# A change to a kernel

A Trainium2 kernel in Tile for eight cores. Each change is traced through the code before it is run; then its result is given, and at the end why.

## The inputs

From the reference program:

~~~python
kernel_name = 'mk_adaln_d1_jaxref_r8_be7687'
~~~

The reference program's inputs, by name, type and shape, before any split over the cores:

~~~text
L0_attn_out: bfloat16 [16, 512, 128]
L0_attn_W_write: bfloat16 [128, 128]
L0_attn_W_read: bfloat16 [128, 128]
L0_attn_decay: bfloat16 [2]
L0_attn_log_alpha: bfloat16 [2]
L0_ffn_router_w: bfloat16 [8, 128]
L0_ffn_w1: bfloat16 [8, 256, 128]
L0_ffn_b1: bfloat16 [8, 256]
L0_ffn_w2: bfloat16 [8, 128, 256]
L0_ffn_b2: bfloat16 [8, 128]
L0_c: bfloat16 [16, 128]
L0_wmod: bfloat16 [128, 768]
~~~

## The kernel

This version passes the check below.

~~~python
import concourse.bass as bass
from concourse import mybir
from concourse.libnrt import PhysicalAddress, logical_to_physical_core_id
from concourse.replica_groups import get_dma_mask_from_physical
ALL = ("core_a", "core_b", "hbm")
BF = mybir.dt.bfloat16
F32 = mybir.dt.float32
ACT = mybir.ActivationFunctionType
ALU = mybir.AluOpType
POOL = mybir.EngineType.Pool
SP = mybir.EngineType.SP
def input_shard_spec():
    return {
        "L0_attn_out": (ALL, None, None),
        "L0_c": (ALL, None),
    }
def _chip(arm):
    base = arm.logical - arm.logical % 8
    phys = [logical_to_physical_core_id(base + r, arm.node_id_4) for r in range(8)]
    return arm.logical % 8, phys
def kernel(tc, ins, outs):
    nc = tc.nc
    out = outs[0]
    x_d = ins["L0_attn_out"]
    groups = [list(range(8))]
    V, A, G_, T = nc.vector, nc.scalar, nc.gpsimd, nc.tensor
    with (
        tc.sbuf_pool(name="const", bufs=1) as cp,
        tc.sbuf_pool(name="work", bufs=2) as wp,
        tc.sbuf_pool(name="hmp", bufs=8) as hp,
        tc.sbuf_pool(name="hsp", bufs=4) as hsp,
        tc.psum_pool(name="acc", bufs=1) as accp,
        tc.psum_pool(name="big", bufs=2) as pp,
        tc.psum_pool(name="mmp", bufs=4) as mp,
        tc.tile_pool(name="dr", bufs=1, space=bass.MemoryType.DRAM) as dp,
    ):
        recv = [dp.tile([7, n, 128], BF, name=f"recv{i}") for i, n in enumerate((512, 256, 256))]
        osb = cp.tile([128, 8, 128], BF, name="osb")
        def ps(name, dt=F32, n=512):
            return pp.tile([128, n], dt, name=name, tag="big")
        def pm(name, dt=F32, n=512):
            return mp.tile([128, n], dt, name=name, tag="mm")
        x = [cp.tile([128, 4, 128], BF, name=f"x{b}") for b in range(2)]
        cst = cp.tile([2, 128], BF, name="cst")
        rwst = cp.tile([8, 128], BF, name="rwst")
        b2st = cp.tile([128, 128], BF, name="b2st")
        b1st = cp.tile([8, 256], BF, name="b1st")
        dec = cp.tile([128, 2], BF, name="dec")
        lal = cp.tile([128, 2], BF, name="lal")
        wmod = cp.tile([128, 768], BF, name="wmod")
        wwr = cp.tile([128, 128], BF, name="wwr")
        wrd = cp.tile([128, 128], BF, name="wrd")
        w1n = cp.tile([128, 8, 2, 128], BF, name="w1n")
        w2n = cp.tile([128, 8, 256], BF, name="w2n")
        w1v = ins["L0_ffn_w1"][:, :, :].rearrange("e (p c) d -> p e c d", c=2)
        w2v = ins["L0_ffn_w2"][:, :, :].rearrange("e h f -> h e f")
        sched = tc.manual_schedule()
        sched.__enter__()
        A.dma_start(out=dec[:], in_=ins["L0_attn_decay"][:].partition_broadcast(128))
        A.dma_start(out=wrd[:], in_=ins["L0_attn_W_read"][:, :])
        A.preload_act_table_set("natural_log_exp_and_others")
        for j in (0, 2):
            nc.sync.dma_start(out=x[0][:, j : j + 2, :], in_=x_d[0, 128 * j : 128 * j + 256, :].rearrange("(j p) d -> p j d", p=128))
        nc.sync.dma_start(out=wmod[:], in_=ins["L0_wmod"][:, :])
        nc.sync.dma_start(out=wwr[:], in_=ins["L0_attn_W_write"][:, :])
        nc.sync.dma_start(out=x[1][:], in_=x_d[1, :, :].rearrange("(j p) d -> p j d", p=128))
        for q in range(2):
            nc.sync.dma_start(out=w1n[:, 4 * q : 4 * q + 4, :, :], in_=w1v[:, 4 * q : 4 * q + 4, :, :])
        for q in range(2):
            nc.sync.dma_start(out=w2n[:, 4 * q : 4 * q + 4, :], in_=w2v[:, 4 * q : 4 * q + 4, :])
        zt = cp.tile([128, 512], BF, name="zt")
        V.memset(zt[:], 0.0)
        ident = cp.tile([128, 128], BF, name="ident")
        V.memset(ident[:], 1.0)
        epsc = cp.tile([128, 1], F32, name="epsc")
        V.memset(epsc[:], 1e-5)
        mhalf = cp.tile([128, 4], F32, name="mhalf")
        V.memset(mhalf[:], -0.5)
        hT = cp.tile([128, 2, 514], BF, name="hT")
        V.memset(hT[:, :, 0:2], 0.0)
        wrT = cp.tile([128, 2, 128], BF, name="wrT")
        V.memset(wrT[:], 0.0)
        V.memset(b2st[:], 0.0)
        upad = [cp.tile([128, 4, 128], BF, name=f"u{b}") for b in range(2)]
        for b in range(2):
            V.memset(upad[b][:], 0.0)
        ones = cp.tile([128, 128], BF, name="ones")
        V.memset(ones[:], 1.0)
        G_.dma_start(out=cst[:], in_=ins["L0_c"][:, :])
        G_.dma_start(out=lal[:], in_=ins["L0_attn_log_alpha"][:].partition_broadcast(128))
        G_.affine_select(out=ident[:], in_=ident[:], compare_op=ALU.is_equal, fill=0.0, base=0,
                         pattern=[[-1, 128]], channel_multiplier=1)
        diff = cp.tile([128, 128], F32, name="diff")
        G_.iota(diff[:], pattern=[[1, 128]], base=-1, channel_multiplier=-1, allow_small_or_imprecise_dtypes=True)
        kcol = cp.tile([128, 1], F32, name="kcol")
        G_.iota(kcol[:], pattern=[[0, 1]], base=127, channel_multiplier=-1, allow_small_or_imprecise_dtypes=True)
        ramp = cp.tile([128, 384], F32, name="ramp")
        G_.iota(ramp[:], pattern=[[1, 384]], base=0, channel_multiplier=0, allow_small_or_imprecise_dtypes=True)
        with tc.collective(replica_groups=groups, shared_outs=[t[:] for t in recv], sems=3) as cc:
            def warm(k, n=512):
                t = pm("warm")
                for _ in range(k):
                    T.matmul(t[:, 0:n], lhsT=zt[:, 0:128], rhs=zt[:, 0:n], start=True, stop=True)
            nmr = [cp.tile([128, 4], F32, name=f"nmr{b}") for b in range(2)]
            def norm_a(b, src, js):
                for j in js:
                    A.activation(xn[0][b][:, j, :], src[:, j, :], ACT.Identity, scale=rs[0][b][:, j : j + 1], bias=nmr[b][:, j : j + 1])
            def nmr_v(b):
                V.scalar_tensor_tensor(out=nmr[b][:], in0=mv[0][b][:, :, 0], scalar=-1.0, in1=rs[0][b][:], op0=ALU.mult, op1=ALU.mult)
            warm(5)
            st = [[cp.tile([128, 4, 6], F32, name=f"st{k}{b}") for b in range(2)] for k in range(2)]
            mv = [[cp.tile([128, 4, 2], F32, name=f"mv{k}{b}") for b in range(2)] for k in range(2)]
            rs = [[cp.tile([128, 4], F32, name=f"rs{k}{b}") for b in range(2)] for k in range(2)]
            xn = [[cp.tile([128, 4, 128], BF, name=f"xn{k}{b}") for b in range(2)] for k in range(2)]
            def bn(k, b, src, js=range(4)):
                for j in js:
                    V.bn_stats(out=st[k][b][:, j, :], in_=src[:, j, :])
            def aggr(k, b):
                for j in range(4):
                    V.bn_aggr(out=mv[k][b][:, j, :], in_=st[k][b][:, j, :])
            def rstd_ln(k, b):
                A.activation(rs[k][b][:], mv[k][b][:, :, 1], ACT.Ln, bias=epsc[:])
            def rstd_exp(k, b):
                A.activation(rs[k][b][:], rs[k][b][:], ACT.Exp, scale=-0.5)
            def rstd_pool(k, b):
                V.tensor_scalar(out=rs[k][b][:], in0=mv[k][b][:, :, 1], scalar1=1e-5, scalar2=None, op0=ALU.add)
                G_.tensor_tensor(out=rs[k][b][:], in0=rs[k][b][:], in1=mhalf[:], op=ALU.pow)
            def norm(k, b, src, js=range(4), eng=V):
                for j in js:
                    eng.tensor_scalar(out=xn[k][b][:, j, :], in0=src[:, j, :], scalar1=mv[k][b][:, j, 0:1],
                                      scalar2=rs[k][b][:, j : j + 1], op0=ALU.subtract, op1=ALU.mult)
            def trans(k, b):
                tp = ps("tp", BF)
                for j in range(4):
                    T.transpose(tp[:, 128 * j : 128 * j + 128], xn[k][b][:, j, :], ident[:])
                return tp
            edec = cp.tile([128, 2], F32, name="edec")
            nlg = cp.tile([128, 2], F32, name="nlg")
            lg = cp.tile([128, 2], F32, name="lg")
            lgc = cp.tile([128, 1], F32, name="lgc")
            cT = cp.tile([128, 2], F32, name="cT")
            sg = cp.tile([128, 2], F32, name="sg")
            sf = cp.tile([128, 2], F32, name="sf")
            sc = cp.tile([128, 2, 2], BF, name="sc")
            mod = cp.tile([128, 6, 2], F32, name="mod")
            opc = cp.tile([128, 6, 2], F32, name="opc")
            sgn = cp.tile([128, 6, 2], F32, name="sgn")
            clp = cp.tile([128, 6, 2], F32, name="clp")
            gat = cp.tile([128, 6, 2], F32, name="gat")
            al = cp.tile([128, 2], F32, name="al")
            M = cp.tile([128, 2, 128], F32, name="M")
            gp = cp.tile([128, 2], F32, name="gp")
            G = cp.tile([128, 3, 128], BF, name="G")
            dga = cp.tile([128, 2, 128], BF, name="dga")
            dgb = cp.tile([128, 2, 128], BF, name="dgb")
            A0 = cp.tile([128, 2, 128], BF, name="A0")
            Wc = cp.tile([128, 2, 2, 128], BF, name="Wc")
            rwT = cp.tile([128, 8], BF, name="rwT")
            b1T = cp.tile([128, 2, 8], F32, name="b1T")
            gbrow = cp.tile([128, 2, 128], F32, name="gbrow")
            W1T = cp.tile([128, 16, 128], BF, name="W1T")
            W2T = cp.tile([128, 16, 128], BF, name="W2T")
            W2G = [cp.tile([128, 16, 128], BF, name=f"W2G{b}") for b in range(2)]
            b2g = [cp.tile([128, 128], BF, name=f"b2g{b}") for b in range(2)]
            CB = cp.tile([128, 8, 1024], BF, name="CB")
            h2T = cp.tile([128, 1024], BF, name="h2T")
            x1 = [accp.tile([128, 4, 128], F32, name=f"x1_{b}") for b in range(2)]
            def evac(eng, o, i):
                if eng is A:
                    A.copy(o, i)
                else:
                    V.tensor_copy(out=o, in_=i)
            def ln1_out(b, tp):
                if b:
                    V.tensor_scalar(out=hT[:, b, 2:514], in0=tp[:], scalar1=opc[:, 1, b : b + 1], scalar2=mod[:, 0, b : b + 1],
                                    op0=ALU.mult, op1=ALU.add)
                    return
                A.activation(hT[:, b, 2:514], tp[:], ACT.Identity, scale=opc[:, 1, b : b + 1], bias=mod[:, 0, b : b + 1])
            def w_src(which, i):
                return w1n[:, i // 2, i % 2, :] if which == 1 else w2n[:, i // 2, i % 2 :: 2]
            def w_T(which, q, t):
                for i in range(8):
                    T.transpose(t[:, 128 * i : 128 * i + 128], w_src(which, 8 * q + i), ident[:])
            def w_ev(which, q, t, eng, half=None):
                dst = (W1T if which == 1 else W2T)[:, 8 * q : 8 * q + 8, :].rearrange("p a b -> p (a b)")
                sl = slice(0, 1024) if half is None else slice(512 * half, 512 * half + 512)
                evac(eng, dst[:, sl], t[:, sl])
            def build_small(alloc, eng):
                sp = alloc("st2", BF, 32)
                T.transpose(sp[:, 0:8], rwst[:], ident[0:8, 0:8])
                for c in range(2):
                    T.transpose(sp[:, 8 + 8 * c : 16 + 8 * c], b1st[:, c::2], ident[0:8, 0:8])
                evac(eng, rwT[:], sp[:, 0:8])
                evac(eng, b1T[:], sp[:, 8:24].rearrange("p (c k) -> p c k", c=2))
            def build_dgb():
                for b in range(2):
                    V.tensor_scalar(out=dgb[:, b, :], in0=ident[:], scalar1=gat[:, 5, b : b + 1], scalar2=None, op0=ALU.mult)
            def gbrow_m(t):
                T.matmul(t[:, 0:256], lhsT=ones[:], rhs=dgb[:].rearrange("p a b -> p (a b)"), start=True, stop=True)
                A.copy(gbrow[:].rearrange("p a b -> p (a b)"), t[:, 0:256])
            def fold_b2(b):
                G_.tensor_tensor(out=b2g[b][:], in0=b2st[:], in1=gbrow[:, b, :], op=ALU.mult)
            def fold_w2(b, q):
                G_.tensor_tensor(out=W2G[b][:, 8 * q : 8 * q + 8, :], in0=W2T[:, 8 * q : 8 * q + 8, :],
                                 in1=gbrow[:, b : b + 1, :].to_broadcast([128, 8, 128]), op=ALU.mult)
            def H(b, n, sh=0):
                return hT[:, b, 2 - sh + 128 * n : 130 - sh + 128 * n]
            hTg, wkg, vv, SM, Pm = {}, {}, {}, {}, {}
            def a_hTg(b, es=range(3)):
                for e in es:
                    t = wp.tile([128, 3 - e, 128], BF, name=f"hTg{e}")
                    G_.tensor_tensor(out=t[:], in0=hT[:, b, 2 + 128 * (e + 1) : 514].rearrange("p (n c) -> p n c", c=128),
                                     in1=G[:, e : e + 1, :].to_broadcast([128, 3 - e, 128]), op=ALU.mult)
                    hTg[b, e] = t
            wkt, ppt = {}, {}
            def a_wc(b, eng):
                evac(eng, Wc[:, b, :, :].rearrange("p h o -> p (h o)"), wct[b])
            wct = {}
            def a_wkm(b):
                wkt[b] = ps("wkp", F32, 384)
                for n in range(3):
                    T.matmul(wkt[b][:, 128 * n : 128 * n + 128], lhsT=H(b, n, 1), rhs=ident[:], start=(n == 0), stop=(n == 2))
            def a_wke(b):
                wkg[b] = wp.tile([128, 3, 2, 64], BF, name="wkg")
                V.tensor_tensor(out=wkg[b][:], in0=wkt[b][:].rearrange("p (n h d) -> p n h d", n=3, h=2),
                                in1=gp[:].unsqueeze(1).unsqueeze(3).to_broadcast([128, 3, 2, 64]), op=ALU.mult)
            vpt = {}
            def a_vm(b, q):
                if q == 0:
                    vv[b] = wp.tile([128, 4, 2, 128], BF, name="vv")
                vpt[b, q] = pm("vps")
                for n in range(2):
                    T.matmul(vpt[b, q][:, 256 * n : 256 * n + 256], lhsT=H(b, 2 * q + n),
                             rhs=Wc[:, b, :, :].rearrange("p h o -> p (h o)"), start=(n == 0), stop=(n == 1))
            def a_ve(b, eng, q):
                evac(eng, vv[b][:, 2 * q : 2 * q + 2, :, :].rearrange("p a h o -> p (a h o)"), vpt[b, q][:])
            spt = {}
            def a_sm(b):
                SM[b] = wp.tile([128, 2, 4, 128], BF, name="SM")
                spt[b] = [pm("sps")[:] for h in range(2)]
                for h in range(2):
                    a_sm1(b, h)
            def a_sm1(b, h):
                if b:
                    if h == 0:
                        SM[b] = wp.tile([128, 2, 4, 128], BF, name="SM")
                        spt[b] = {}
                    spt[b][h] = ps("sps")[:]
                sl = slice(64 * h, 64 * h + 64)
                for n in range(4):
                    T.matmul(spt[b][h][:, 128 * n : 128 * n + 128], lhsT=H(b, n, 1)[sl], rhs=H(b, n)[sl],
                             start=(n == 0), stop=(n == 3))
            def a_se(b):
                for h in range(2):
                    a_se1(b, h)
            def a_se1(b, h):
                    V.tensor_tensor(out=SM[b][:, h, :, :], in0=spt[b][h].rearrange("p (n c) -> p n c", n=4),
                                    in1=M[:, h : h + 1, :].to_broadcast([128, 4, 128]), op=ALU.mult)
            def a_pm(b):
                Pp = ppt[b] = (pm if b else ps)("Pp", F32, 384)
                for n in range(3):
                    for h in range(2):
                        sl = slice(64 * h, 64 * h + 64)
                        T.matmul(Pp[sl, 128 * n : 128 * n + 128], lhsT=wkg[b][:, n, h, :], rhs=vv[b][:, n, h, :],
                                 start=(n == 0), stop=(n == 2))
            def a_pe(b, eng):
                Pm[b] = wp.tile([128, 3, 128], BF, name="Pm")
                evac(eng, Pm[b][:].rearrange("p a b -> p (a b)"), ppt[b][:])
            def a_x1a(b):
                X = x1[b]
                T.matmul(X[:].rearrange("p a b -> p (a b)"), lhsT=ident[:], rhs=x[b][:].rearrange("p a b -> p (a b)"),
                         start=True, stop=False)
                for n in range(4):
                    T.matmul(X[:, n, :], lhsT=H(b, n), rhs=dga[:, b, :], start=False, stop=False)
            def a_x1b(b):
                for h in range(2):
                    for n in range(4):
                        T.matmul(x1[b][:, n, :], lhsT=SM[b][:, h, n, :], rhs=vv[b][:, n, h, :], start=False, stop=False)
            def a_x1c(b):
                for n in range(1, 4):
                    for m in range(n):
                        T.matmul(x1[b][:, n, :], lhsT=hTg[b, n - 1 - m][:, m, :], rhs=Pm[b][:, m, :], start=False,
                                 stop=(n == 3 and m == 2))
            def ln2_out(b, eng, tp):
                o = h2T[:, 512 * b : 512 * b + 512]
                if eng is A:
                    A.activation(o, tp[:], ACT.Identity, scale=opc[:, 4, b : b + 1], bias=mod[:, 3, b : b + 1])
                else:
                    V.tensor_scalar(out=o, in0=tp[:], scalar1=opc[:, 4, b : b + 1], scalar2=mod[:, 3, b : b + 1],
                                    op0=ALU.mult, op1=ALU.add)
            rt = {}
            lpt, upt = {}, {}
            def r_lm(b):
                lp = lpt[b] = ps("lp", F32, 32)[:] if b else wt[:, 480:512]
                for n in range(4):
                    o = 512 * b + 128 * n
                    T.matmul(lp[:, 8 * n : 8 * n + 8], lhsT=h2T[:, o : o + 128], rhs=rwT[:], start=(n == 0), stop=(n == 3))
            def r_top(b):
                lg8 = lpt[b].rearrange("p (n e) -> p n e", n=4)
                mx = wp.tile([128, 4, 8], F32, name="mx")
                for n in range(4):
                    V.max(out=mx[:, n, :], in_=lg8[:, n, :])
                ms = wp.tile([128, 4, 1], F32, name="ms")
                V.tensor_tensor(out=ms[:], in0=mx[:, :, 0:1], in1=mx[:, :, 1:2], op=ALU.add)
                mk = wp.tile([128, 4, 8], F32, name="mk")
                V.tensor_tensor(out=mk[:], in0=lg8, in1=mx[:, :, 1:2].to_broadcast([128, 4, 8]), op=ALU.is_ge)
                z = wp.tile([128, 4, 8], F32, name="z")
                V.scalar_tensor_tensor(out=z[:], in0=ms[:].to_broadcast([128, 4, 8]), scalar=-0.5, in1=lg8,
                                       op0=ALU.mult, op1=ALU.add)
                th = wp.tile([128, 4, 8], F32, name="th")
                rt[b] = th, mk, z, upad[b][:, :, 0:8]
            def r_tanh(b):
                th, mk, z, u = rt[b]
                A.activation(th[:], z[:], ACT.Tanh)
            uT = [cp.tile([128, 512], BF, name=f"uT{b}") for b in range(2)]
            def r_u(b):
                th, mk, z, u = rt[b]
                V.scalar_tensor_tensor(out=u, in0=th[:], scalar=1.0, in1=mk[:], op0=ALU.add, op1=ALU.mult)
            def r_up(b):
                u = rt[b][3]
                up = upt[b] = ps("up")
                for n in range(4):
                    T.matmul(up[:, 128 * n : 128 * n + 128], lhsT=upad[b][:, n, :], rhs=ident[:], start=(n == 0), stop=(n == 3))
            def r_ut(b):
                V.tensor_copy(out=uT[b][:], in_=upt[b][:])
                for e in range(8):
                    nc.sync.dma_start(out=CB[:, e, 512 * b : 512 * b + 512], in_=uT[b][e : e + 1, :].unsqueeze(1).to_broadcast([1, 128, 512]))
            def y_b2(b):
                for n in range(4):
                    T.matmul(x1[b][:, n, :], lhsT=uT[b][:, 128 * n : 128 * n + 128], rhs=b2g[b][:],
                             start=False, stop=False,
                             skip_group_check=True)
            units = [(e, 0, 512) for e in range(8)] + [(e, 512, 512) for e in range(6)]
            units += [(e, t0, 256) for t0 in (512, 768) for e in (6, 7)]
            steps = []
            for k, (e, t0, tn) in enumerate(units):
                steps += [(k, c, 0, tn) for c in range(2)]
            mt, hmt, hst = {}, {}, {}
            def mm1(s):
                k, c, o0, n = steps[s]
                e, t0, tn = units[k]
                mt[s] = pm("mm")
                if 8 <= s < 14:
                    T.matmul(mt[s][:, 0:256], lhsT=zt[:, 0:128], rhs=zt[:, 0:256], start=True, stop=True)
                for o in range(0, n, 512):
                    w = min(512, n - o)
                    T.matmul(mt[s][:, o : o + w], lhsT=W1T[:, 2 * e + c, :], rhs=h2T[:, t0 + o0 + o : t0 + o0 + o + w],
                             start=True, stop=True)
            def gelu(s):
                k, c, o0, n = steps[s]
                e, t0, tn = units[k]
                if k not in hmt:
                    hmt[k] = hp.tile([128, 2, 512], BF, name="hmid")
                A.activation(hmt[k][:, c, o0 : o0 + n], mt.pop(s)[:, 0:n], ACT.Gelu, bias=b1T[:, c, e : e + 1])
            def gate(k, eng=V, cs=(0, 2), ts=None):
                e, t0, tn = units[k]
                if k not in hst:
                    hst[k] = hsp.tile([128, 2, 512], BF, name="hs")
                a, z = cs
                i, j = ts or (0, tn)
                eng.tensor_tensor(out=hst[k][:, a:z, i:j], in0=hmt[k][:, a:z, i:j],
                                  in1=CB[:, e : e + 1, t0 + i : t0 + j].to_broadcast([128, z - a, j - i]), op=ALU.mult)
            def mm2(k, cs=(0, 1), blks=None):
                e, t0, tn = units[k]
                for c in cs:
                    for blk in blks or range(t0 // 128, (t0 + tn) // 128):
                        o = 128 * blk - t0
                        T.matmul(x1[blk // 4][:, blk % 4, :], lhsT=hst[k][:, c, o : o + 128], rhs=W2G[t0 // 512][:, 2 * e + c, :],
                                 start=False, stop=False, skip_group_check=True)
            def send(piece, t0, tn):
                b, o0 = divmod(t0, 512)
                tok = "(j p) d -> p j d"
                src = osb[:, t0 // 128 : (t0 + tn) // 128, :]
                for arm in tc.SwitchCoreId([POOL, SP], n=512):
                    r, phys = _chip(arm)
                    if r == 0:
                        for k in range(t0 // 256, (t0 + tn) // 256):
                            own(k, G_)
                        cc.wait_entry_barrier(synchronizes=[recv[piece][:]])
                        total = sum(get_dma_mask_from_physical(phys[k], phys[0]).bit_count() for k in range(1, 8))
                        cc.wait_inc(cc.sems[piece], total, acquire=[recv[piece][:]])
                        nc.sync.dma_start(out=out[2 + b :: 2, o0 : o0 + tn, :], in_=recv[piece][:])
                    else:
                        dst = PhysicalAddress.from_phys(phys[0])
                        cc.remote_dma(recv[piece][r - 1, :, :].rearrange(tok, p=128), src, remote_sem=cc.sems[piece],
                                      pid=dst.pnc, routing_id=dst.rid,
                                      dma_engine_mask=get_dma_mask_from_physical(phys[r], phys[0]))
            wx = x1[1][:].rearrange("p a b -> p (a b)").bitcast(BF)
            A.activation(edec[:], dec[:], ACT.Exp, scale=-1.0)
            stp = ps("stp", BF, 128)
            T.transpose(stp[:, 0:2], cst[:], ident[0:2, 0:2])
            bn(0, 0, x[0], (0, 1))
            V.tensor_copy(out=cT[:], in_=stp[:, 0:2])
            A.activation(sg[:], cT[:], ACT.Exp, scale=-1.0)
            A.activation(nlg[:], edec[:], ACT.Ln, bias=1.0)
            A.activation(sg[:], sg[:], ACT.Ln, bias=1.0)
            bn(0, 0, x[0], (2, 3))
            G_.tensor_scalar(out=lg[:], in0=nlg[:], scalar1=-1.0, scalar2=None, op0=ALU.mult)
            for h in range(2):
                sl = slice(64 * h, 64 * h + 64)
                G_.tensor_scalar(out=lgc[sl, :], in0=nlg[sl, h : h + 1], scalar1=-1.0, scalar2=None, op0=ALU.mult)
            A.activation(al[:], lal[:], ACT.Exp)
            A.activation(sg[:], sg[:], ACT.Exp, scale=-1.0)
            G_.dma_start(out=rwst[:], in_=ins["L0_ffn_router_w"][:, :])
            G_.dma_start(out=b1st[:], in_=ins["L0_ffn_b1"][:, :])
            G_.dma_start(out=b2st[0:8, :], in_=ins["L0_ffn_b2"][:, :])
            aggr(0, 0)
            A.activation(gp[:, 0:1], kcol[:], ACT.Exp, scale=lg[:, 0:1])
            rstd_ln(0, 0)
            A.activation(gp[:, 1:2], kcol[:], ACT.Exp, scale=lg[:, 1:2])
            rstd_exp(0, 0)
            warm(1)
            wrp = ps("wrp", BF, 128)
            T.transpose(wrp[:], wrd[:], ident[:])
            V.tensor_tensor(out=sc[:, 0, :], in0=cT[:], in1=sg[:], op=ALU.mult)
            V.tensor_tensor(out=sf[:], in0=cT[:], in1=sg[:], op=ALU.mult)
            V.tensor_scalar(out=wrT[0:64, 0, :], in0=wrp[0:64, :], scalar1=al[0:64, 0:1], scalar2=None, op0=ALU.mult)
            V.tensor_tensor(out=sc[:, 1, :], in0=sf[:], in1=sc[:, 0, :], op=ALU.subtract)
            V.tensor_scalar(out=wrT[64:128, 1, :], in0=wrp[64:128, :], scalar1=al[64:128, 1:2], scalar2=None, op0=ALU.mult)
            nmr_v(0)
            warm(4, 256)
            mps = ps("mps", F32, 24)
            for i in range(6):
                T.matmul(mps[:, 4 * i : 4 * i + 4], lhsT=wmod[:, 128 * i : 128 * i + 128],
                         rhs=sc[:].rearrange("p a b -> p (a b)"), start=(i == 0), stop=(i == 5))
            a0p = ps("a0p", F32, 256)
            for h in range(2):
                T.matmul(a0p[:, 128 * h : 128 * h + 128], lhsT=wrT[:, h, :], rhs=wwr[:], start=(h == 0), stop=(h == 1))
            warm(2, 256)
            norm_a(0, x[0], (3,))
            norm(0, 0, x[0], (0,))
            V.tensor_reduce(out=mod[:], in_=mps[:].rearrange("p (i s b) -> p i b s", i=6, s=2),
                            axis=mybir.AxisListType.X, op=ALU.add)
            norm(0, 0, x[0], (1, 2))
            V.scalar_tensor_tensor(out=clp[:], in0=mod[:], scalar=-1.0, in1=mod[:], op0=ALU.mult, op1=ALU.max)
            V.tensor_scalar(out=sgn[:], in0=mod[:], scalar1=0.0, scalar2=0.5, op0=ALU.is_ge, op1=ALU.subtract)
            V.tensor_scalar(out=opc[:], in0=mod[:], scalar1=1.0, scalar2=None, op0=ALU.add)
            V.scalar_tensor_tensor(out=gat[:], in0=clp[:], scalar=0.25, in1=sgn[:], op0=ALU.max, op1=ALU.mult)
            A.activation(G[:].rearrange("p a b -> p (a b)"), ramp[:], ACT.Exp, scale=lgc[:])
            A.copy(A0[:].rearrange("p h d -> p (h d)"), a0p[:])
            tp0 = trans(0, 0)
            for b in range(2):
                V.tensor_scalar(out=dga[:, b, :], in0=ident[:], scalar1=gat[:, 2, b : b + 1], scalar2=2.0,
                                op0=ALU.mult, op1=ALU.mult)
            def decay_mask(h):
                A.activation(M[:, h, :], diff[:], ACT.Exp, scale=lg[:, h : h + 1])
                G_.affine_select(out=M[:, h, :], in_=M[:, h, :], compare_op=ALU.is_gt, fill=0.0, base=0,
                                 pattern=[[1, 128]], channel_multiplier=-1)
            ln1_out(0, tp0)
            w_T(1, 0, wx)
            for b in range(2):
                wct[b] = pm("wcp")[:, 0:256] if b == 0 else ps("wcp", F32, 256)[:]
                for h in range(2):
                    T.matmul(wct[b][:, 128 * h : 128 * h + 128], lhsT=A0[:, h, :], rhs=dga[:, b, :],
                             start=(h == 0), stop=(h == 1))
            a_hTg(0, (2,))
            decay_mask(0)
            decay_mask(1)
            a_hTg(0, (0, 1))
            a_wc(0, V)
            build_dgb()
            bn(0, 1, x[1], (0,))
            a_wkm(0)
            a_vm(0, 0)
            a_sm(0)
            a_vm(0, 1)
            a_x1a(0)
            a_wke(0)
            a_se(0)
            a_ve(0, A, 0)
            a_ve(0, A, 1)
            a_wc(1, A)
            a_pm(0)
            a_x1b(0)
            a_pe(0, A)
            w_ev(1, 0, wx, A, 0)
            bn(0, 1, x[1], (1, 2, 3))
            aggr(0, 1)
            rstd_ln(0, 1)
            rstd_exp(0, 1)
            w_ev(1, 0, wx, A, 1)
            a_x1c(0)
            bn(1, 0, x1[0], (0, 1))
            nmr_v(1)
            bn(1, 0, x1[0], (2, 3))
            w1q = pm("w1q", BF, 1024)
            w_T(1, 1, w1q)
            w_T(2, 0, wx)
            aggr(1, 0)
            norm_a(1, x[1], (0,))
            rstd_ln(1, 0)
            rstd_exp(1, 0)
            norm_a(1, x[1], (1,))
            A.preload_act_table_set("gelu_and_others")
            w_ev(2, 0, wx, A)
            norm(0, 1, x[1], (3, 2))
            build_small(ps, V)
            wt = pm("warm")
            def dummy(k, n=512):
                for _ in range(k):
                    T.matmul(wt[:, 0:n], lhsT=zt[:, 0:128], rhs=zt[:, 0:n], start=True, stop=True)
            dummy(2)
            tp1 = trans(0, 1)
            norm(1, 0, x1[0])
            w_ev(1, 1, w1q, V, 0)
            tp2 = ps("tp", BF)
            for j in range(4):
                T.transpose(tp2[:, 128 * j : 128 * j + 128], xn[1][0][:, j, :], ident[:])
                if j < 3:
                    dummy(1, 256)
            gbrow_m(wt)
            ln2_out(0, V, tp2)
            ln1_out(1, tp1)
            w_ev(1, 1, w1q, V, 1)
            a_hTg(1)
            mm1(0)
            r_lm(0)
            mm1(1)
            r_top(0)
            a_wkm(1)
            a_sm1(1, 0)
            a_vm(1, 0)
            a_vm(1, 1)
            mm1(2)
            a_x1a(1)
            def w2q_T():
                ev["w2q"] = ps("w2q", BF, 1024)
                w_T(2, 1, ev["w2q"])
            def own(k, eng=A):
                eng.dma_start(out=out[k // 2, 256 * (k % 2) : 256 * (k % 2) + 256, :].rearrange("(j p) d -> p j d", p=128),
                            in_=osb[:, 2 * k : 2 * k + 2, :])
            def d(f, *a):
                return lambda: f(*a)
            def fin_copy(eng, n0, b=1):
                evac(eng, osb[:, 4 * b + n0 : 4 * b + n0 + 2, :].rearrange("p a b -> p (a b)"),
                     x1[b][:, n0 : n0 + 2, :].rearrange("p a b -> p (a b)"))
            pre = {
                1: [d(r_tanh, 0), d(a_wke, 1), d(r_u, 0), d(r_up, 0)],
                13: [d(r_tanh, 1), d(r_u, 1), d(r_up, 1), d(r_ut, 1)],
            }
            ev = {
                0: [d(fold_b2, 0), d(fold_w2, 0, 0)],
                1: [d(a_ve, 1, A, 0), d(a_ve, 1, A, 1), d(a_se1, 1, 0), d(r_ut, 0), d(a_sm1, 1, 1), d(a_se1, 1, 1),
                    d(a_pm, 1), d(a_pe, 1, V), d(a_x1b, 1), d(fold_w2, 1, 0)],
                2: [d(a_x1c, 1), d(bn, 1, 1, x1[1]), d(aggr, 1, 1), d(rstd_pool, 1, 1)],
                3: [d(w2q_T)],
                4: [lambda: w_ev(2, 1, ev["w2q"], V), d(fold_w2, 0, 1), d(fold_b2, 1), d(fold_w2, 1, 1)],
                5: [d(y_b2, 0), d(gate, 0), d(mm2, 0)],
                6: [d(norm, 1, 1, x1[1])],
                7: [lambda: ev.update(tp=trans(1, 1)), d(gate, 1), lambda: ln2_out(1, V, ev["tp"])],
                8: [d(mm2, 1), d(r_lm, 1), d(gate, 2)],
                9: [d(r_top, 1), d(gate, 3), d(mm2, 2)],
                10: [d(mm2, 3)],
                11: [d(gate, 4)],
                12: [d(gate, 5, G_), d(mm2, 4)],
                13: [d(gate, 6)],
                15: [d(mm2, 6), d(gate, 7)],
                16: [d(mm2, 5)],
                17: [d(mm2, 7), d(fin_copy, V, 0, 0), d(fin_copy, V, 2, 0), lambda: send(0, 0, 512), d(gate, 8)],
                18: [d(y_b2, 1), d(mm2, 8)],
                19: [d(gate, 9)],
                20: [d(mm2, 9)],
                21: [d(gate, 10)],
                23: [d(mm2, 10), d(gate, 11)],
                25: [d(mm2, 11), d(gate, 12)],
                27: [d(mm2, 12), d(gate, 13)],
                29: [d(mm2, 13), d(gate, 14)],
                31: [d(mm2, 14), d(gate, 15)],
                33: [d(mm2, 15), d(gate, 16), d(fin_copy, V, 0), lambda: send(1, 512, 256)],
                34: [d(mm2, 16), d(gate, 17, V, (0, 1))],
            }
            LA = 3
            for s in range(len(steps)):
                gelu(s)
                for f in pre.get(s, ()):
                    f()
                if s + LA < len(steps):
                    mm1(s + LA)
                for f in ev.get(s, ()):
                    f()
            gate(17, V, (1, 2))
            mm2(17)
            fin_copy(A, 2)
            send(2, 768, 256)
            sched.__exit__(None, None, None)
~~~

## The check

Each version is built for the chip and then run in the instruction-level simulator with its race detector on. The run must end, and the outputs must be finite and agree with the reference within bounds. A version can fail by a data race, a semaphore race, a deadlock, NaN or inf, wrong values, a read of memory that it has not written, or a refusal by the build. The simulator fills memory that was never written with NaN and refuses most reads of bytes that still belong to an earlier tile. Tile gives a tile its slot at its first write; tiles of one tag take their slots in the order in which the code first writes them, while other ready work may be reordered; a deadlock over slots is found when the kernel is built.

## Change 1, to the kernel above

~~~diff
--- before.py
+++ after.py
@@ -200,9 +200,9 @@
                 A.copy(gbrow[:].rearrange("p a b -> p (a b)"), t[:, 0:256])
             def fold_b2(b):
                 G_.tensor_tensor(out=b2g[b][:], in0=b2st[:], in1=gbrow[:, b, :], op=ALU.mult)
-            def fold_w2(b, q):
-                G_.tensor_tensor(out=W2G[b][:, 8 * q : 8 * q + 8, :], in0=W2T[:, 8 * q : 8 * q + 8, :],
-                                 in1=gbrow[:, b : b + 1, :].to_broadcast([128, 8, 128]), op=ALU.mult)
+            def fold_w2(b, i, j):
+                G_.tensor_tensor(out=W2G[b][:, i:j, :], in0=W2T[:, i:j, :],
+                                 in1=gbrow[:, b : b + 1, :].to_broadcast([128, j - i, 128]), op=ALU.mult)
             def H(b, n, sh=0):
                 return hT[:, b, 2 - sh + 128 * n : 130 - sh + 128 * n]
             hTg, wkg, vv, SM, Pm = {}, {}, {}, {}, {}
@@ -272,8 +272,8 @@
                          start=True, stop=False)
                 for n in range(4):
                     T.matmul(X[:, n, :], lhsT=H(b, n), rhs=dga[:, b, :], start=False, stop=False)
-            def a_x1b(b):
-                for h in range(2):
+            def a_x1b(b, hs=range(2)):
+                for h in hs:
                     for n in range(4):
                         T.matmul(x1[b][:, n, :], lhsT=SM[b][:, h, n, :], rhs=vv[b][:, n, h, :], start=False, stop=False)
             def a_x1c(b):
@@ -340,7 +340,7 @@
                 k, c, o0, n = steps[s]
                 e, t0, tn = units[k]
                 mt[s] = pm("mm")
-                if 8 <= s < 14:
+                if 8 <= s < 11:
                     T.matmul(mt[s][:, 0:256], lhsT=zt[:, 0:128], rhs=zt[:, 0:256], start=True, stop=True)
                 for o in range(0, n, 512):
                     w = min(512, n - o)
@@ -522,7 +522,6 @@
             a_vm(1, 0)
             a_vm(1, 1)
             mm1(2)
-            a_x1a(1)
             def w2q_T():
                 ev["w2q"] = ps("w2q", BF, 1024)
                 w_T(2, 1, ev["w2q"])
@@ -535,28 +534,30 @@
                 evac(eng, osb[:, 4 * b + n0 : 4 * b + n0 + 2, :].rearrange("p a b -> p (a b)"),
                      x1[b][:, n0 : n0 + 2, :].rearrange("p a b -> p (a b)"))
             pre = {
-                1: [d(r_tanh, 0), d(a_wke, 1), d(r_u, 0), d(r_up, 0)],
-                13: [d(r_tanh, 1), d(r_u, 1), d(r_up, 1), d(r_ut, 1)],
+                1: [d(r_tanh, 0), d(a_wke, 1), d(r_u, 0), d(r_up, 0), d(a_se1, 1, 0), d(r_ut, 0), d(a_sm1, 1, 1), d(a_se1, 1, 1),
+                    d(a_x1a, 1)],
+                12: [d(r_tanh, 1), d(r_u, 1), d(r_up, 1), d(r_ut, 1)],
             }
             ev = {
-                0: [d(fold_b2, 0), d(fold_w2, 0, 0)],
-                1: [d(a_ve, 1, A, 0), d(a_ve, 1, A, 1), d(a_se1, 1, 0), d(r_ut, 0), d(a_sm1, 1, 1), d(a_se1, 1, 1),
-                    d(a_pm, 1), d(a_pe, 1, V), d(a_x1b, 1), d(fold_w2, 1, 0)],
-                2: [d(a_x1c, 1), d(bn, 1, 1, x1[1]), d(aggr, 1, 1), d(rstd_pool, 1, 1)],
+                0: [d(fold_b2, 0), d(fold_w2, 0, 0, 8)],
+                1: [d(a_ve, 1, A, 0), d(a_ve, 1, A, 1), d(a_pm, 1), d(a_pe, 1, V), d(a_x1b, 1, (0,)), d(fold_w2, 1, 0, 4)],
+                2: [d(a_x1b, 1, (1,)), d(a_x1c, 1), d(bn, 1, 1, x1[1]), d(aggr, 1, 1), d(rstd_pool, 1, 1)],
                 3: [d(w2q_T)],
-                4: [lambda: w_ev(2, 1, ev["w2q"], V), d(fold_w2, 0, 1), d(fold_b2, 1), d(fold_w2, 1, 1)],
-                5: [d(y_b2, 0), d(gate, 0), d(mm2, 0)],
+                4: [d(gate, 0), lambda: w_ev(2, 1, ev["w2q"], V), d(fold_w2, 0, 8, 16), d(fold_w2, 1, 4, 8), d(fold_b2, 1),
+                    d(fold_w2, 1, 8, 16), d(y_b2, 0)],
+                5: [d(mm2, 0)],
                 6: [d(norm, 1, 1, x1[1])],
                 7: [lambda: ev.update(tp=trans(1, 1)), d(gate, 1), lambda: ln2_out(1, V, ev["tp"])],
                 8: [d(mm2, 1), d(r_lm, 1), d(gate, 2)],
                 9: [d(r_top, 1), d(gate, 3), d(mm2, 2)],
                 10: [d(mm2, 3)],
                 11: [d(gate, 4)],
-                12: [d(gate, 5, G_), d(mm2, 4)],
+                12: [d(gate, 5), d(mm2, 4)],
                 13: [d(gate, 6)],
+                14: [d(mm2, 5)],
                 15: [d(mm2, 6), d(gate, 7)],
-                16: [d(mm2, 5)],
-                17: [d(mm2, 7), d(fin_copy, V, 0, 0), d(fin_copy, V, 2, 0), lambda: send(0, 0, 512), d(gate, 8)],
+                16: [d(gate, 8)],
+                17: [d(mm2, 7), d(fin_copy, V, 0, 0), d(fin_copy, V, 2, 0), lambda: send(0, 0, 512)],
                 18: [d(y_b2, 1), d(mm2, 8)],
                 19: [d(gate, 9)],
                 20: [d(mm2, 9)],
~~~

### Trace

1. Hunks in order.
- `fold_w2(b, i, j)`: slice bounds replace the quarter index. Touches `W2G`, `W2T`, `gbrow`.
- `a_x1b(b, hs=range(2))`: heads become selectable. Touches the PSUM bank `x1[b]`.
- `mm1`: the filler matmul now runs for s = 8, 9, 10 instead of 8..13. Touches tag "mm".
- `a_x1a(1)` leaves the prologue.
- `pre[1]` gains `a_se1(1,0)`, `r_ut(0)`, `a_sm1(1,1)`, `a_se1(1,1)`, `a_x1a(1)`; `pre[13]` becomes `pre[12]`. Touches tag "big", `x1[1]`, `uT`, `CB`.
- `ev`: folds split; `a_x1b(1)` split over 1 and 2; `gate(0)` and `y_b2(0)` move from 5 to 4; `gate(5)` moves from G_ to V; `mm2(5)` moves from 16 to 14; `gate(8)` moves from 17 to 16. Touches tags "hmid" and "hs".

2. Does every caller of `fold_w2` have the new arity, and is all of `W2G` covered? The calls are (0,0,8), (1,0,4), (0,8,16), (1,4,8), (1,8,16). Both batches get 0..16. The broadcast `[128, j - i, 128]` matches 8 or 4 rows. Rows 0..7 of `W2T` come from `w_ev(2, 0, wx, A)` in the prologue. Rows 8..15 come from `w_ev(2, 1, ev["w2q"], V)`, which stands before both (.., 8, 16) folds in `ev[4]`. The operands are SBUF, legal for GpSimd. Sound.

3. Is the bank `x1[1]` still used correctly with `a_x1a(1)` moved? Its earlier use is as `wx`, last read by `w_ev(2, 0, wx, A)`, ahead of the loop. `a_x1a` opens with `start=True` over all 512 columns, and the Trainium skill's PSUM page says such a first matmul clears the written-bits of the whole bank on the quadrants written. The adds, `a_x1b(1,(0,))` in `ev[1]`, `a_x1b(1,(1,))` and `a_x1c(1)` in `ev[2]`, all come later on TensorE, and `bn(1, 1, x1[1])` follows them. The group order holds.

4. Do the two "big" slots lock up in `pre[1]`? Entering it, the live tiles are `wkp` (from `a_wkm(1)`) and `sps` head 0. `a_wke(1)` reads `wkp`, then `r_up(0)` takes that slot for `up`. `a_se1(1,0)` drains head 0, `r_ut(0)` drains `up`, then `a_sm1(1,1)` takes a slot. Vector runs wke, u, se head 0, uT copy, se head 1; TensorE runs up, sps head 1, x1a. Each wait points to something earlier in the written order. No cycle. Later `w2q` (3), `tp` (7), `lp` (8) and `up` (pre 12) each find an earlier reader listed: `w_ev` in 4, `ln2_out` in 7, `r_top(1)` in 9.

5. Tag "mm", four slots: `w1q`, `wt`, mm0, mm1, then vps(1,0), vps(1,1), mm2, mm3, mm4. At s = 1, `mm1(4)` needs the slot of vps(1,0), drained by `a_ve(1, A, 0)` in `ev[1]`. ScalarE reaches that after `gelu(1)` and `r_tanh(0)`. The latter needs only `r_top(0)`, so nothing there depends on `mm1(4)`. `Pp` then needs vps(1,1), drained by the second `a_ve`, listed before `a_pm`. Closed.

6. Does `a_x1b(1,(0,))` find its operands? `SM[1]` head 0 comes from `a_se1(1,0)`, `vv[1]` from the two `a_ve` calls in the same entry. Head 1 comes from `a_se1(1,1)` in `pre[1]`. Present.

7. `y_b2(0)` at 4 reads `uT[0]` (`pre[1]`) and `b2g[0]` (`ev[0]`). The statistics and `norm(1, 0, x1[0])` on `x1[0]` are in the prologue. Fine. `pre[12]` needs `z` of `r_top(1)` from `ev[9]`; its `CB` columns 512.. are first wanted by unit 8. Fine.

8. The moved gates depend on which steps write each `hmid` tile. `steps += [(k, c, 0, tn) for c in range(2)]` gives unit k the steps 2k (c = 0) and 2k+1 (c = 1). `gelu(s)` writes only `hmt[k][:, c, o0 : o0 + n]`. The default gate reads `hmt[k][:, a:z, i:j]` with `cs=(0, 2)`, so both halves.
- gate(0) at 4: written at 0 and 1.
- gate(5) at 12: written at 10 and 11.
- gate(6) at 13: 12 and 13. gate(7) at 15: 14 and 15.
- gate(8) at 16: unit 8 is `(0, 512, 512)`, steps 16 and 17.

9. Follow s = 16. `gelu(16)` has `steps[16] = (8, 0, 0, 512)`; it creates `hmt[8]` and writes `[:, 0, 0:512]`. There is no `pre[16]`. `mm1(19)` is issued. Then `16: [d(gate, 8)]` runs `V.tensor_tensor` over `hmt[8][:, 0:2, 0:512]`. The half `[:, 1, :]` is written by `gelu(17)`, which the loop traces only at s = 17. At the gate no instruction has written that half.

10. Could dependency tracking delay the gate until `gelu(17)`? Dependencies are drawn from accesses in the order traced: a read followed by a write makes the write wait for the read. `gelu(17)` is therefore ordered after the gate. `sched = tc.manual_schedule()` wraps this, and nothing printed makes the Vector read wait for a later ScalarE write.

11. What bytes lie in that half? "hmid" has `bufs=8`; units 0..7 take the eight slots and `hmt[8]` is the ninth tile, so it takes a slot given up by an earlier unit, by rotation that of `hmt[0]`, whose last reader is `gate(0)`. The bytes of half 1 still belong to that earlier tile. The simulator refuses such a read; numerically it would also gate the wrong activations into `mm2(8)`.

12. The rest, briefly. "hs", four slots: gate(8) wants the slot of unit 4, released by `mm2(4)` in `ev[12]`; gate(9) wants unit 5, `mm2(5)` in 14. Neither blocks. `gate(17, V, (0, 1))` at 34 reads half 0 only, written at 34, with the other half after the loop; gate(8) has no such split. Gate(5) on Vector uses SBUF operands only, legal. The shorter filler range only drops writes that the `start=True` matmul overwrites.

13. Weighing: the slot and accumulation moves close. One fault stands, on every schedule: `gate(8)` reads the second half of `hmt[8]` before `gelu(17)` has written it, from a recycled slot. The forecast is a refused read of another tile's bytes, with wrong values as the lesser alternative.

Verdict before the run: it reads memory that it has not written, or goes out of bounds (chance of passing: 3 in 100).

### Result

The version read memory that it had not written, or went out of bounds.

~~~text
concourse.bass_interp.WorkerFailure: Worker process crashed during simulation: 1 (exit code 1), 2 (exit code 1), 3 (exit code 1), 4 (exit code 1), 5 (exit code 1), 6 (exit code 1), 7 (exit code 1), 8 (exit code 1)
Worker 1 raised RuntimeError: Attempt to read data for sbuf tensor hmid_780 (id: 124) accessed memory that's potentially conflicting with
- hmid_520 (line 353, id: 101)
(The other workers' errors are in this exception's `raised`, and on stderr.)
~~~

## Trying a fix

Step 9 of the trace found this fault. `hmid_780`, the tensor being read, is `hmt[8]`; `hmid_520`, the tensor in conflict, is likely `hmt[0]`, from the eight-slot rotation of step 11. The repair must place the read of half 1 behind `gelu(17)`.

~~~diff
--- before.py
+++ after.py
@@ -557,6 +557,5 @@
                 14: [d(mm2, 5)],
                 15: [d(mm2, 6), d(gate, 7)],
-                16: [d(gate, 8)],
-                17: [d(mm2, 7), d(fin_copy, V, 0, 0), d(fin_copy, V, 2, 0), lambda: send(0, 0, 512)],
+                17: [d(gate, 8), d(mm2, 7), d(fin_copy, V, 0, 0), d(fin_copy, V, 2, 0), lambda: send(0, 0, 512)],
                 18: [d(y_b2, 1), d(mm2, 8)],
                 19: [d(gate, 9)],
~~~

At s = 17 the loop traces `gelu(17)` before `ev[17]`, so both halves of `hmt[8]` are written before the gate reads them. The gate stays ahead of the two `fin_copy` calls. Its "hs" slot is released by `mm2(4)` in `ev[12]`, and `mm2(8)` follows at 18, so no new slot cycle appears. The remaining risk is a race or wrong value elsewhere in the change that the crash hid; the trace and a recount of the gates show none. Chance of passing: 93 in 100.

The patched version passed the check.

The run confirms that tracing `gate(8)` in entry 17, after `gelu(17)`, removes the refused read and that no further fault shows in the check; the patched version was not run on a chip. The patch cures the fault and gives up only the gate's place at 16, still ahead of both `fin_copy` calls. Halves (0, 1) at 16 and (1, 2) at 17, as unit 17 has them, are an untried alternative.

## Why change 1 failed

The deciding rule is that, for most reads, a tile's region must be written, in the traced order, before it is read; the refusal of such a read comes from the check's description and the message, the traced order from step 10. Before the change, `gate(8)` stood in entry 17, after `gelu(17)`, which protected both halves. By the code, a chip, which does not refuse such a read, would give wrong finite values: the gate would multiply an earlier unit's activations by `CB`, and `mm2(8)` would add them to `x1[1]` (not run).

The trace in hindsight. Steps 8 to 11 decided it, and they hold. One phrase in step 1 is false: "slice bounds replace the quarter index"; the old `q` took 0 and 1 over 8 of 16 rows each, so it was a half index. The closing list of step 4 is imprecise: `w_ev` in 4 comes after `w2q` at 3, and the slots that `w2q` and `tp` take are first freed by `r_ut(0)` and `a_se1(1, 1)` in `pre[1]`; its conclusion stands. The result settles the lesser alternative of step 13: the simulator refused the read before any wrong value was compared. The closures in steps 2 to 7 and 12 agree with the patched version, which keeps those edits and passed, though no run tested any of them alone.

To carry over. When a consumer is moved earlier in a software-pipelined step table, list which steps write each part of the tile it reads and check that the last of them is traced before it, particularly where the tile's tag reuses slots.
